# A change to a kernel

A Trainium2 kernel in Tile. Each change is traced through the code before it is run; then its result is given, and at the end why.

## The inputs

From the reference program:

~~~python
kernel_name = 'mk_seq_preln_d2_jaxref_r8_7569d6'
~~~

The reference program's inputs, by name, type and shape:

~~~text
L0_attn_x: float32 [4, 512, 256]
L0_attn_slope_rate: float32 [16, 1, 1]
L0_attn_W_qkvu: float32 [1024, 256]
L0_attn_W_out: float32 [256, 256]
L0_ffn_SU_ug: float32 [256]
L0_ffn_SU_dp: float32 [1024]
L0_ffn_Wscale_ug: float32 [2048]
L0_ffn_Wscale_dp: float32 [256]
L0_ffn_W_up: float32 [1024, 256]
L0_ffn_W_gate: float32 [1024, 256]
L0_ffn_W_down: float32 [256, 1024]
L1_attn_Wq: float32 [256, 256]
L1_attn_Wk: float32 [64, 256]
L1_attn_Wv: float32 [64, 256]
L1_attn_Wo: float32 [256, 256]
L1_ffn_ln_w: float32 [256]
L1_ffn_ff_ln_w: float32 [256]
L1_ffn_wq: float32 [256, 2048]
L1_ffn_wk: float32 [256, 512]
L1_ffn_wv: float32 [256, 512]
L1_ffn_wo: float32 [2048, 256]
L1_ffn_wg: float32 [256, 16]
L1_ffn_w1: float32 [16, 256, 256]
L1_ffn_w3: float32 [16, 256, 256]
L1_ffn_w2: float32 [16, 256, 256]
~~~

## The kernel

This version passes the check below. Parts that the changes do not touch are left out, as marked.

~~~python
from contextlib import ExitStack
import numpy as np
import concourse.bass as bass
import concourse.tile as tile
from concourse import mybir
from concourse._compat import with_exitstack
from concourse.masks import make_identity
F32 = mybir.dt.float32
I32 = mybir.dt.int32
AF = mybir.ActivationFunctionType
ALU = mybir.AluOpType
AX = mybir.AxisListType
P = 128
B = 4
S = 512
D = 256
NT = S // P
# ... lines 18 to 21 left out
TOP_K = 4
NEXP = 16
CAP = B * S
NSLOT = B * S * TOP_K // P + NEXP - 1
NFIRST = ((B - 1) * S * TOP_K - NEXP * (P - 1) + P - 1) // P
ROW = 288
# ... lines 28 to 94 left out
):
# ... lines 96 to 102 left out
    def open_psum(stack, name):
        pool_of["ps"] = stack.enter_context(
            tc.tile_pool(name=name, bufs=2, space=bass.MemoryType.PSUM)
# ... lines 106 to 144 left out
    def transposed_pair(dst, col, srcs, scale=None):
        pt = psum1("pt").rearrange("p (c n) -> p c n", c=KC)
        for i, src in enumerate(srcs):
            for c in range(KC):
                nc.tensor.transpose(
                    pt[:, c, i * P : (i + 1) * P], src[:, c * P : (c + 1) * P], ident
                )
        if scale is None:
# ... lines 153 to 178 left out
    def layernorm(b, pool, tag, bufs):
# ... lines 180 to 185 left out
        tiles = []
        for t in range(NT):
# ... lines 188 to 192 left out
            tiles.append(xn)
        return tiles
    def layernorm_T(b):
        tiles = layernorm(b, common, "xn", 6)
# ... lines 197 to 207 left out
    def project_tok(dst, srcT, tok, w, cols, chunks=None):
        chunks = list(range(w.shape[1])) if chunks is None else chunks
# ... lines 210 to 216 left out
    with ExitStack() as l0:
        wp = l0.enter_context(tc.tile_pool(name="w_l0", bufs=1))
        cst0 = wp.tile([P, C_L0], F32, tag="cst0", name="cst0")
        c_l0.append(cst0)
# ... lines 221 to 247 left out
        with ExitStack() as a0:
# ... lines 249 to 251 left out
            ps0 = a0.enter_context(
                tc.tile_pool(name="ps_a0", bufs=1, space=bass.MemoryType.PSUM)
# ... lines 254 to 266 left out
            xns, xnTs, kss, q2s, qds, vzs, uTs, ouTs, ssqs, invs, sms, pos, kds, sqs = (
                {} for _ in range(14)
# ... lines 269 to 285 left out
            def normal_T(b, half):
# ... lines 287 to 289 left out
                for i in range(2):
                    xn = xns.pop(b * NT + 2 * half + i)
# ... lines 292 to 329 left out
            def token_values(b, half):
# ... lines 331 to 335 left out
                for i in range(2):
# ... lines 337 to 339 left out
                    src = pv[:, i, :].rearrange("p (r e d) -> p r e d", e=2, d=16)
                    dst = vz.rearrange("p (r e) d -> p r e d", e=2)
                    for eo in range(2):
                        nc.scalar.copy(
                            dst[:, :, eo, 16 * eo : 16 * eo + 16], src[:, :, eo, :]
# ... lines 345 to 357 left out
            def scores(b, t):
# ... lines 359 to 361 left out
                for m in range(2):
                    for r in range(4):
                        rows = slice(32 * r, 32 * r + 32)
                        nc.tensor.matmul(
                            ss[r][:, m], lhsT=kss[b][rows, m, tok(t)],
                            rhs=q2s[b][rows, m, :, tok(t)], start=True, stop=True,
# ... lines 368 to 386 left out
            def next_state(b, t):
                pkv = bank("pkv")
                flat = vzs[b, t].rearrange("p h d -> p (h d)")
                for m in range(2):
                    vs = flat[:, m * 256 : (m + 1) * 256].rearrange(
                        "p (r x d) -> p r x d", x=4, d=16
                    )[:, :, 0:4:3, :]
                    nc.tensor.matmul(
# ... lines 395 to 397 left out
                        lhsT=kds[b, t][:, m * P : (m + 1) * P], rhs=vs,
# ... lines 399 to 412 left out
            def weigh0(b, t):
                po = ps0.tile([P, 512], F32, tag="po", name="po0")
                pos = po[:, :D].rearrange("p (m q) -> p m q", m=2)
                sm = sms.pop((b, t))
# ... lines 417 to 443 left out
            def square_sum(b, t):
                pq = bank("pssq")
                nc.tensor.matmul(
                    pq[:, 0:1], lhsT=sqs.pop((b, t)), rhs=ones0, start=True, stop=True
# ... lines 448 to 501 left out
            for n in range(B * NT):
# ... lines 503 to 507 left out
                elif b + 1 < B:
# ... lines 509 to 531 left out
        with ExitStack() as f0:
# ... lines 533 to 549 left out
            src, dst = wtmp, wdn
            for h in (1, 2, 4):
                sv, dv = (
                    w.rearrange("p (n two h) d -> p n two h d", two=2, h=h)
                    for w in (src, dst)
# ... lines 555 to 560 left out
                src, dst = dst, src
            wde = wp.tile([P, 8, D], F32, tag="wde", name="wde")
            for a in range(0, 8, 2):
                ph = psum1("phd").rearrange("p (i d) -> p i d", i=2)
                nc.tensor.matmul(
                    ph, lhsT=C("hpos"), rhs=src[:, a : a + 2, :], start=True, stop=True
# ... lines 567 to 604 left out
    wp4 = w4.enter_context(tc.tile_pool(name="w_a2", bufs=1))
# ... lines 606 to 618 left out
        wqs[i] = wp4.tile([P, KC, 2 * P], F32, tag="wq4", bufs=3, name="wq4")
# ... lines 620 to 624 left out
    dram = ctx.enter_context(
        tc.tile_pool(name="dram", bufs=1, space=bass.MemoryType.DRAM)
    )
    xs = dram.tile([NEXP * CAP, ROW], F32, tag="xs", name="xs")
    accs = [
        dram.tile([B * S + P, D], F32, tag=f"acc{i}", name=f"acc{i}") for i in range(2)
    ]
    lists = [dram.tile([P, 5], F32, tag=f"list{i}", name=f"list{i}") for i in range(2)]
# ... lines 633 to 637 left out
    zero = wp3.tile([P, ROW], F32, tag="zero", name="zero")
    nc.gpsimd.memset(zero, 0.0)
    def clear(rows):
        n, width = rows.shape
        nc.sync.dma_start(
            out=rows.rearrange("(n p) d -> p n d", p=P),
# ... lines 644 to 652 left out
    def rows(g):
        return slice(32 * g, 32 * g + 32)
    banks.close()
    with ExitStack() as a1:
# ... lines 657 to 660 left out
        psa = a1.enter_context(
            tc.tile_pool(name="ps_a1", bufs=7, space=bass.MemoryType.PSUM)
# ... lines 663 to 666 left out
        for i in range(2):
            v1 = ap1.tile([P, NT, 4, 32], F32, tag=f"v1_{i}", bufs=1, name=f"v1_{i}")
            nc.gpsimd.memset(v1, 1.0)
            v1s.append(v1)
        to_sums = [i + 16 if i < 16 else i for i in range(32)]
        xnTs, qp1, kr1, mT1, ao1, pv1 = ({} for _ in range(6))
        def rows_of(b):
            tiles = []
            for t in range(NT):
# ... lines 676 to 681 left out
                tiles.append(xn)
            xnTs[b] = ap1.tile([P, KC, S], F32, tag="xnT1", name="xnT1")
            return tiles
        def turn1(b, half, srcs):
            pt = unit1("pt1").rearrange("p (c n) -> p c n", c=KC)
            for i, src in enumerate(srcs):
                for c in range(KC):
                    nc.tensor.transpose(
                        pt[:, c, i * P : (i + 1) * P], src[:, c * P : (c + 1) * P], ident
# ... lines 691 to 699 left out
        def queries1(b, pair, i):
# ... lines 701 to 703 left out
            else:
                q = ap1.tile([P, S], F32, tag="qp", bufs=4, name="qp")
                nc.gpsimd.tensor_tensor(q, qparts.pop((b, pair)), part, ALU.add)
                qp1[b, pair] = q
        def keys1(b, i):
# ... lines 709 to 713 left out
            nc.gpsimd.tensor_tensor(kr1[b], kparts.pop(b), part, ALU.add)
# ... lines 715 to 740 left out
        def row_fill1(b, j, t):
            top = tops[NT * (b % 2) + t]
            for g in range(4):
                sc = unit1("sc")
                nc.tensor.matmul(
                    sc, lhsT=qp1[b, j // 2][rows(g), tok(t)],
                    rhs=kz1[b, j % 2][rows(g), :],
# ... lines 748 to 760 left out
        def col_fill1(b, j, c):
            us = [unit1("sT") for _ in range(4)]
            qr, km = qr1[b, j]
            for g in range(4):
                nc.tensor.matmul(
                    us[g], lhsT=km[rows(g), tok(c)], rhs=qr[rows(g), :],
# ... lines 767 to 772 left out
        def weigh1(b, j, c, pT):
            if c == 0:
                pv1[b, j] = psa.tile([P, 512], F32, tag="oT", bufs=1, name="oT")
            for g in range(4):
                nc.tensor.matmul(
                    pv1[b, j][rows(g), :], lhsT=v1s[b % 2][:, c, g, :],
                    rhs=pT[:, g, :], start=(c == 0), stop=(c == NT - 1),
                )
        def sums1(b, j):
# ... lines 782 to 784 left out
            nc.scalar.copy(raw, pv1.pop((b, j)))
# ... lines 786 to 815 left out
        def extra1():
            if fill1:
                fill1.pop(0)()
# ... lines 819 to 821 left out
        for k in range(-4 * NT, 4 * NT * B + 2):
# ... lines 823 to 826 left out
            if i == 3 and b + 1 < B:
                fill1.append(lambda b=b: values1(b + 1))
# ... lines 829 to 841 left out
            if held is not None:
# ... lines 843 to 848 left out
            if last is not None:
# ... lines 850 to 852 left out
            last = at + (pT,) if pT is not None else None
# ... lines 854 to 865 left out
    with ExitStack() as a2:
        a2.enter_context(tc.manual_schedule())
        rp = m1.enter_context(tc.tile_pool(name="route", bufs=1, side="right"))
        ap2 = a2.enter_context(tc.tile_pool(name="a2", bufs=2))
        units = []
        psu = a2.enter_context(
            tc.tile_pool(name="ps_a2", bufs=4, space=bass.MemoryType.PSUM)
        )
        units.append((psu, 4))
# ... lines 875 to 877 left out
        NU = 4 * B
        hTs, zs, krs, vsrs, qrs, lots, pend = ({} for _ in range(7))
        scores, probs, turned, heaps, wides, rsb, oTs, vds = ({} for _ in range(8))
        held = []
        putting_off = [False]
        def drain(fn):
            if putting_off[0]:
                held.append(fn)
            else:
                fn()
        def drain_one():
            if held:
                held.pop(0)()
        def norm_rows(b):
            hTs[b] = ap2.tile([P, KC, S], F32, tag="hT", bufs=2, name="hT")
            hn = []
            for t in range(NT):
                i = b * NT + t
                h = rp.tile([P, D], F32, tag="hn", bufs=4, name="hn")
# ... lines 897 to 900 left out
                hn.append(h)
            return hn
        def normed(b):
            zs[b] = rp.tile([P, NT, D], F32, tag="z", bufs=2, name="z")
# ... lines 905 to 910 left out
        def turn(dst, col, srcs, scale):
            pt = unit("pt").rearrange("p (c n) -> p c n", c=KC)
            for i, src in enumerate(srcs):
                for c in range(KC):
                    nc.tensor.transpose(
                        pt[:, c, i * P : (i + 1) * P], src[:, c * P : (c + 1) * P], ident
# ... lines 917 to 924 left out
        def rope_half(dst, half, w, at, hT, scale):
            pr = unit("pr")
            project(pr, w, slice(at, at + P), hT, slice(0, S))
            def leave():
                raw = ap2.tile([P, S], F32, tag="raw4", bufs=2, name="raw4")
# ... lines 930 to 936 left out
                ):
                    part = ap2.tile([P, S], F32, tag="part4", bufs=1, name="part4")
                    nc.gpsimd.tensor_tensor(part, raw, R(name), ALU.mult)
                    nc.gpsimd.tensor_tensor(dst[:, i, :], dst[:, i, :], part, op)
            drain(leave)
        def fetch_q(k):
            if k < 2 * NU:
                wqs[k] = wp4.tile([P, KC, 2 * P], F32, tag="wq4", bufs=3, name="wq4")
                nc.sync.dma_start(out=wqs[k], in_=w_q4[k % 8])
        def q_lo(k):
            if k >= 2 * NU:
                return
            qrs[k] = ap2.tile([P, 2, S], F32, tag="qr4", bufs=4, name="qr4")
            rope_half(qrs[k], 0, wqs[k], 0, hTs[k // 8], 1.0)
        def q_hi(k):
            if k >= 2 * NU:
                return
            rope_half(qrs[k], 1, wqs.pop(k), P, hTs[k // 8], 1.0)
            fetch_q(k + 3)
        def keys_lo(q):
            pend[q] = ap2.tile([P, 2, S], F32, tag="krq", bufs=1, name="krq")
            rope_half(pend[q], 0, wk4, 256 * (q % 2), hTs[q // 2], -0.125)
        def keys_hi(q):
            rope_half(pend[q], 1, wk4, 256 * (q % 2) + P, hTs[q // 2], -0.125)
        def twice(u):
            kr = ap2.tile([P, 2, S], F32, tag="kr4", bufs=2, name="kr4")
            part = slice(64 * (u % 2), 64 * (u % 2) + 64)
            for i in range(2):
                nc.sync.dma_start(
                    out=kr[64 * i : 64 * i + 64, :, :], in_=pend[u // 2][part, :, :]
                )
            krs[u] = kr
        def values(q, half):
            if half == 0:
                pend["v"] = ap2.tile([P, NT, 256], F32, tag="vs4", bufs=1, name="vs4")
            pv = unit("pv4").rearrange("p (t n) -> p t n", t=2)
            for i in range(2):
                project_tok(
                    pv[:, i, :], hTs[q // 2], tok(2 * half + i), wv4,
                    slice(256 * (q % 2), 256 * (q % 2) + 256),
                )
            vs = pend["v"]
# ... lines 979 to 998 stand in the diff
            ((0, 0, 0), (2, 0, P)),
            ((0, 1, 0), (2, 1, P)),
            ((1, 0, 0), (1, 1, 2 * P)),
        )
        PARTS = {"3": ((3, 0),), "02": ((0, 0), (2, P)), "1": ((1, 0),)}
        PHASE_OF = ("3", "3", "02", "02", "1")
        def fill(n):
            u, f = divmod(n, 5)
            if f == 0:
                for name in ("mx", "sm", "rs"):
                    lots[u, name] = ap2.tile([P, NT, 8], F32, tag=name, bufs=2, name=name)
            scs = [psu.tile([P, 512], F32, tag="sc", bufs=4, name="sc4") for _ in range(4)]
            for t, jj, at in FILLS[f]:
                w = (t + 1) * P
                for ab in range(2):
                    for s in range(4):
                        nc.tensor.matmul(
                            scs[s][:, at : at + w],
                            lhsT=qrs[2 * u + jj][rows(s), ab, tok(t)],
                            rhs=krs[u][rows(s), ab, :w],
                            start=(ab == 0), stop=(ab == 1),
                        )
            scores[n] = scs
        def least(n):
            u, f = divmod(n, 5)
            mx = lots[u, "mx"]
            probs[n] = []
            for s, sc in enumerate(scores.pop(n)):
                masked = ap2.tile([P, S], F32, tag=f"masked{s}", bufs=1, name="masked")
                for t, jj, at in FILLS[f]:
                    part = slice(at, at + (t + 1) * P)
                    i = 4 * jj + s
                    nc.vector.tensor_tensor_reduce(
                        masked[:, part], sc[:, part],
                        C("cmask")[:, S - (t + 1) * P :], 1.0, 3e38, ALU.add, ALU.min,
                        mx[:, t, i : i + 1],
                    )
                probs[n].append(masked)
        def exps(n, s):
# ... lines 1038 to 1045 left out
        def turn_blocks(n):
            u, f = divmod(n, 5)
            phase = PHASE_OF[f]
            if (u, phase) not in turned:
                turned[u, phase] = [
                    ap2.tile([P, 4, S], F32, tag=f"pT{g}", bufs=2, name="pT4")
                    for g in range(2)
                ]
            for s, p in enumerate(probs.pop(n)):
# ... lines 1055 to 1063 left out
        def weigh(u, phase, lo, hi):
            if lo == 0:
                heaps[u, phase] = [
                    unit("po4") for _ in range(4)
                ]
            for c in range(lo, hi):
                for a in range(4):
                    on = [
                        i for i, (t, _) in enumerate(PARTS[phase]) if 4 * t + a >= c
                    ]
                    if not on:
                        continue
                    first, last = on[0], on[-1] + 1
                    for g in range(2):
                        src = turned[u, phase][g][rows(a), :, :]
                        if len(on) == 2:
                            src = src.rearrange("p j (x n) -> p x j n", n=P)
                            src = src[:, 0:2, :, 32 * c : 32 * c + 32]
                        else:
                            at = PARTS[phase][first][1] + 32 * c
                            src = src[:, :, at : at + 32]
                        nc.tensor.matmul(
# ... lines 1086 to 1088 left out
                            lhsT=vsrs[u][rows(a), c, 64 * g : 64 * g + 64],
                            rhs=src, start=(c == 0), stop=(4 * PARTS[phase][first][0] + a == c),
                            skip_group_check=True,
                        )
        def invert(n):
            u, f = divmod(n, 5)
            if f in (1, 3, 4):
                for t, _ in PARTS[PHASE_OF[f]]:
                    nc.vector.reciprocal(lots[u, "rs"][:, t, :], lots[u, "sm"][:, t, :])
        def widen(u, t):
            wides[u, t] = ap2.tile([P, 8, 64], F32, tag="wide", bufs=2, name="wide")
# ... lines 1100 to 1102 left out
        def inverses(u, t):
            pq = unit("pq4")
            wide = wides.pop((u, t)).rearrange("p (j g) n -> p j (g n)", g=2)
            for j in range(4):
                nc.tensor.transpose(pq[:, tok(j)], wide[:, j, :], ident)
            rsb[u, t] = ap2.tile([P, S], F32, tag="rsb", bufs=2, name="rsb")
            to = rsb[u, t]
            drain(lambda: nc.scalar.copy(to, pq))
        def weighed(u, phase):
            heap = heaps.pop((u, phase))
            del turned[u, phase]
            for i, (t, _) in enumerate(PARTS[phase]):
                inv = rsb.pop((u, t)).rearrange("p (j n) -> p j n", j=4)
                oTs[u, t] = ap2.tile([P, 4, P], F32, tag="oT4", bufs=3, name="oT4")
                for a in range(4):
                    nc.vector.tensor_tensor(
                        oTs[u, t][:, :, 32 * a : 32 * a + 32],
                        heap[a][:, i * P : (i + 1) * P].rearrange("p (j n) -> p j n", j=4),
                        inv[:, :, 32 * a : 32 * a + 32], ALU.mult,
                    )
        def out_proj(u, t):
            py = unit("py4")
            oT = oTs.pop((u, t))
# ... lines 1126 to 1129 left out
                )
            z = zs[u // 4][:, t, :]
            def leave():
                y = ap2.tile([P, D], F32, tag="y4", bufs=2, name="y4")
                nc.scalar.copy(y, py[:, :D])
                nc.gpsimd.tensor_tensor(z, z, y, ALU.add)
            drain(leave)
        def route(b):
            z = zs[b]
            st = {}
            def squares():
                ssq = stat.tile([P, NT], F32, tag="ssq", name="ssq")
                for t in range(NT):
                    junk = rp.tile([P, D], F32, tag="hn", bufs=4, name="junk")
                    nc.scalar.activation(
                        junk, z[:, t, :], AF.Square, accum_out=ssq[:, t : t + 1]
                    )
                st["ssq"] = ssq
            def root():
                st["v"] = stat.tile([P, NT], F32, tag="rt_v", name="rt_v")
                nc.gpsimd.tensor_scalar(
                    st["v"], st["ssq"], 1.0 / D, EPS_RMS, ALU.mult, ALU.add
                )
                st["y"] = stat.tile([P, NT], F32, tag="rt_y", name="rt_y")
                nc.scalar.activation(st["y"], st["v"], AF.Ln)
                nc.scalar.activation(st["y"], st["y"], AF.Exp, scale=-0.5)
            def scale():
                y, r = st["y"], stat.tile([P, NT], F32, tag="rt_r", name="rt_r")
                nc.gpsimd.tensor_tensor(r, y, y, ALU.mult)
                nc.gpsimd.tensor_tensor(r, r, st["v"], ALU.mult)
                nc.gpsimd.tensor_scalar(r, r, -0.5, 1.5, ALU.mult, ALU.add)
                nc.gpsimd.tensor_tensor(r, r, y, ALU.mult)
                st["inv"] = r
                st["hn"] = []
                for t in range(NT):
                    h = rp.tile([P, D], F32, tag="hn", bufs=4, name="hn")
                    nc.gpsimd.tensor_scalar(
                        h, z[:, t, :], st["inv"][:, t : t + 1], None, ALU.mult
                    )
                    st["hn"].append(h)
# ... lines 1170 to 1176 stand in the diff
                    nc.gpsimd.memset(hx[:, D + NEXP :], 0.0)
                    i = b * NT + t
                    nc.gpsimd.tensor_copy(
                        hx[:, D + NEXP : D + NEXP + 1].bitcast(I32), idt[:, i : i + 1]
                    )
                    st["hx"].append(hx)
            def turn_half(half):
                if half == 0:
                    st["h2"] = rp.tile([P, KC, S], F32, tag="h2", bufs=1, name="h2")
                turn(
                    st["h2"], 2 * half * P, st["hn"][2 * half : 2 * half + 2],
                    SM("ff_ln_w"),
                )
            def logits():
                pl = unit("pl").rearrange("p (t n) -> p t n", t=NT)
                for t in range(NT):
                    project_tok(pl[:, t, :NEXP], st["h2"], tok(t), wg, slice(0, NEXP))
                st["lg"] = rp.tile([P, NT, NEXP], F32, tag="lg", bufs=1, name="lg")
                drain(lambda: nc.scalar.copy(st["lg"], pl[:, :, :NEXP]))
                st["rank"] = rp.tile([P, NT, NEXP], F32, tag="rank", bufs=1, name="rank")
            def residual():
                for t in range(NT):
                    xi = xt[b * NT + t]
                    nc.gpsimd.tensor_tensor(xi, xi, z[:, t, :], ALU.add)
            def ranks(half):
                ts = slice(2 * half, 2 * half + 2)
                shape = [P, 2, NEXP, NEXP]
                lg = st["lg"][:, ts, :]
                mine = lg.unsqueeze(3).to_broadcast(shape)
                other = lg.unsqueeze(2).to_broadcast(shape)
                both = rp.tile([P, 2, S], F32, tag="h2", bufs=1, name="both")
                above, same = (
                    both[:, i, :].rearrange("p (t e f) -> p t e f", e=NEXP, f=NEXP)
                    for i in range(2)
                )
                nc.vector.tensor_tensor(above, other, mine, ALU.is_gt)
                nc.vector.tensor_tensor(same, other, mine, ALU.is_equal)
                sv = same.rearrange("p t e f -> p t (e f)")
                nc.gpsimd.tensor_tensor(
# ... lines 1216 to 1223 left out
            def gates():
                lg = st["lg"]
                sel = rp.tile([P, NT, NEXP], F32, tag="selx", bufs=1, name="selx")
                nc.vector.tensor_scalar(sel, st["rank"], float(TOP_K), None, ALU.is_lt)
                mx = stat.tile([P, NT], F32, tag="mx", name="mx")
                nc.vector.tensor_reduce(mx, lg, AX.X, ALU.max)
                ex = rp.tile([P, NT, NEXP], F32, tag="ex", bufs=1, name="ex")
                nc.vector.tensor_tensor(
                    ex, lg, mx.unsqueeze(2).to_broadcast([P, NT, NEXP]), ALU.subtract
                )
                nc.scalar.activation(ex, ex, AF.Exp)
                st["ex"], st["sel"] = ex, sel
            def shares():
                ex, sel = st["ex"], st["sel"]
                nc.vector.tensor_tensor(ex, ex, sel, ALU.mult)
                den = stat.tile([P, NT], F32, tag="den", name="den")
                nc.vector.tensor_reduce(den, ex, AX.X, ALU.add)
                rden = stat.tile([P, NT], F32, tag="rden", name="rden")
                nc.vector.reciprocal(rden, den)
                for t in range(NT):
                    nc.gpsimd.tensor_scalar(
                        st["hx"][t][:, D : D + NEXP], ex[:, t, :], rden[:, t : t + 1],
                        None, ALU.mult,
                    )
            def places():
                sel = st["sel"]
                pc = unit("pc").rearrange("p (t n) -> p t n", n=NEXP)
                for t in range(NT):
                    for u in range(t + 1):
                        nc.tensor.matmul(
                            pc[:, t, :], lhsT=C("tri") if u == t else ones,
                            rhs=sel[:, u, :], start=(u == 0), stop=(u == t),
                        )
                for u in range(NT):
                    nc.tensor.matmul(
                        pc[:, NT, :], lhsT=ones, rhs=sel[:, u, :],
                        start=(u == 0), stop=(u == NT - 1),
                    )
                pos = rp.tile([P, NT, NEXP], F32, tag="pos", bufs=1, name="pos")
                nc.vector.tensor_tensor(
                    pos, pc[:, :NT, :], run.unsqueeze(1).to_broadcast([P, NT, NEXP]),
                    ALU.add,
                )
# ... lines 1267 to 1273 stand in the diff
                    )
                nc.vector.tensor_tensor(
                    eq, eq, st["pos"].unsqueeze(1).to_broadcast([P, TOP_K, NT, NEXP]),
                    ALU.mult,
                )
                at = rp.tile([P, TOP_K, NT], F32, tag="at", bufs=1, name="at")
                nc.vector.tensor_reduce(at, eq, AX.X, ALU.add)
                st["at"] = rp.tile([P, TOP_K, NT], I32, tag="ati", bufs=2, name="ati")
                nc.vector.tensor_copy(st["at"], at)
            def scatter(t, k):
                ins = nc.gpsimd.indirect_dma_start(
                    out=xs[:, :],
                    out_offset=bass.IndirectOffsetOnAxis(
                        ap=st["at"][:, k, t : t + 1], axis=0
                    ),
                    in_=st["hx"][t][:, :],
                    in_offset=None,
                )
                tc.declare_no_dep(ins.ins, group="scatter", reason="rows of their own")
                tc.declare_no_dep(ins.ins, group="last", reason="rows of their own")
                tc.declare_no_dep(ins.ins, group="reads", reason="rows of full tiles")
                tc.add_to_no_dep_group("last" if b == B - 1 else "scatter", ins.ins)
                scattered[b == B - 1].append(ins.ins.name)
                nc.gpsimd.memset(gap, 0.0)
            def turned_both():
                turn_half(1)
                routed.append(b)
            pause = (False, lambda: None)
            return [
                (False, squares), (False, root), (False, scale), (False, rows_out),
                (False, residual), (True, lambda: turn_half(0)), (True, turned_both),
                (True, logits), (False, lambda: ranks(0)), pause, (False, lambda: count(0)),
# ... lines 1306 to 1313 stand in the diff
        valid = wp1.tile([P, NSLOT], I32, tag="valid", name="valid")
        wats = wp1.tile([P, NSLOT], I32, tag="wats", name="wats")
        wrows = wp1.tile([P, NEXP], I32, tag="wrows", name="wrows")
        place = wp1.tile([P, NEXP], F32, tag="place", name="place")
        goes = wp1.tile([P, NSLOT], I32, tag="goes", name="goes")
        taken = wp1.tile([P, NEXP], F32, tag="taken", name="taken")
        nc.gpsimd.iota(goes, [[0, NSLOT]], base=B * S, channel_multiplier=1)
        nc.vector.memset(taken, 0.0)
        def plan_tiles(phase):
            lo, hi = PHASES[phase]
            pos = C("iota")
            def small(name, n=NEXP):
                return rp.tile([P, n], F32, tag=name, name=name)
            cnt, tiles, first = small("cnt"), small("tiles"), small("first")
            nc.vector.tensor_scalar(cnt, C("e16"), -float(CAP), 1.0, ALU.mult, ALU.add)
            nc.vector.tensor_tensor(cnt, cnt, run, ALU.add)
            cube = rp.tile([P, NEXP, NEXP], F32, tag="cube", name="cube")
            wide = [P, NEXP, NEXP]
            some = cnt
            if phase == 0:
                some = small("some")
                nc.vector.tensor_scalar(some, cnt, 0.5 - P, None, ALU.add)
            nc.vector.tensor_tensor(
                cube, some.unsqueeze(2).to_broadcast(wide),
                C("m128").unsqueeze(1).to_broadcast(wide), ALU.is_gt,
            )
            nc.vector.tensor_reduce(tiles, cube, AX.X, ALU.add)
            nc.vector.tensor_tensor(tiles, tiles, taken, ALU.subtract)
            nc.vector.tensor_tensor(
                cube, C("before").rearrange("p (e f) -> p e f", f=NEXP),
                tiles.unsqueeze(1).to_broadcast(wide), ALU.mult,
            )
            nc.vector.tensor_reduce(first, cube, AX.X, ALU.add)
            mine, past = small("mine"), small("past")
            nc.vector.tensor_scalar(mine, first, pos, None, ALU.is_le)
            nc.vector.tensor_tensor(past, first, tiles, ALU.add)
            nc.vector.tensor_scalar(past, past, pos, None, ALU.is_gt)
            nc.vector.tensor_tensor(mine, mine, past, ALU.mult)
            if phase == 0:
                nc.vector.tensor_scalar(
# ... lines 1354 to 1360 left out
                nc.vector.tensor_tensor(
                    cube, C("before").rearrange("p (e f) -> p e f", f=NEXP),
                    used.unsqueeze(1).to_broadcast(wide), ALU.mult,
                )
                nc.vector.tensor_reduce(ahead, cube, AX.X, ALU.add)
# ... lines 1366 to 1368 left out
                nc.vector.tensor_tensor(ahead, ahead, used, ALU.mult)
                nc.vector.tensor_tensor(place, place, ahead, ALU.add)
            info = rp.tile([P, 5, NEXP], F32, tag="info", name="info")
            off = small("off")
            if phase == 0:
                nc.vector.tensor_scalar(off, first, -1.0, None, ALU.mult)
            else:
                nc.vector.tensor_tensor(off, taken, first, ALU.subtract)
            nc.vector.tensor_scalar(off, off, float(P), None, ALU.mult)
            nc.vector.tensor_copy(info[:, 0, :], C("e16"))
            nc.vector.tensor_scalar(info[:, 1, :], C("e16"), float(CAP), None, ALU.mult)
            nc.vector.tensor_tensor(info[:, 1, :], info[:, 1, :], off, ALU.add)
            nc.vector.tensor_tensor(info[:, 2, :], cnt, off, ALU.subtract)
            nc.vector.tensor_scalar(info[:, 3, :], place, float(WIDE), None, ALU.mult)
            nc.vector.tensor_tensor(
                info[:, :4, :], info[:, :4, :],
                mine.unsqueeze(1).to_broadcast([P, 4, NEXP]), ALU.mult,
            )
            nc.vector.scalar_tensor_tensor(
                info[:, 4, :], place, pos, C("e16"), ALU.is_equal, ALU.mult
            )
            tab = small("tab", 5)
            nc.vector.memset(tab, 0.0)
            nc.vector.tensor_reduce(tab[:, :5], info, AX.X, ALU.add)
            at128 = small("at128", 1)
            nc.vector.tensor_scalar(at128, pos, float(P), None, ALU.mult)
            nc.vector.tensor_tensor(tab[:, 1:2], tab[:, 1:2], at128, ALU.add)
            nc.vector.tensor_tensor(tab[:, 2:3], tab[:, 2:3], at128, ALU.subtract)
            nc.sync.dma_start(out=lists[phase], in_=tab)
            nc.sync.dma_start(
                out=tall[:, lo:hi, :],
                in_=lists[phase][: hi - lo, :].unsqueeze(0).to_broadcast([P, hi - lo, 5]),
            )
            nc.vector.tensor_copy(starts[:, lo:hi], tall[:, lo:hi, 1])
            nc.vector.tensor_scalar(
                valid[:, lo:hi], tall[:, lo:hi, 2], C("iota"), None, ALU.is_gt
            )
            nc.vector.tensor_copy(wats[:, lo:hi], tall[:, lo:hi, 3])
            if phase == 0:
                nc.vector.tensor_scalar(
# ... lines 1409 to 1419 stand in the diff
                        piece()
                        break
                else:
                    return
        def fresh(b):
            hn = []
            return [
                (False, lambda: hn.extend(norm_rows(b))),
                (False, lambda: normed(b)),
                (True, lambda: turn(hTs[b], 0, hn[:2], SM("ln_w"))),
                (True, lambda: turn(hTs[b], 2 * P, hn[2:], SM("ln_w"))),
            ]
        start = fresh(0)
        for i in (0, 2, 3):
            start[i][1]()
        keys_lo(0)
        keys_hi(0)
        twice(0)
        q_lo(0)
        q_hi(0)
        twice(1)
        q_lo(1)
# ... lines 1442 to 1448 stand in the diff
            u, f = divmod(n, 5)
            v = u - 1
            on = u < NU
            q = u // 2 + 1
            putting_off[0] = on
            if made < B and u >= 4 * made - 2 and (made < 2 or made - 2 in routed):
                soon.extend(fresh(made))
                made += 1
            if u % 2 == 1 and q < 2 * B and f == 0:
                soon.append((True, lambda q=q: keys_lo(q)))
                soon.append((True, lambda q=q: keys_hi(q)))
                soon.append((False, lambda q=q: twice(2 * q)))
                soon.append((True, lambda q=q: values(q, 0)))
                soon.append((True, lambda q=q: values(q, 1)))
            if u % 4 == 0 and f == 4 and 0 < u < 4 * B:
                later.extend(route(u // 4 - 1))
                if u // 4 == B - 1:
# ... lines 1466 to 1474 stand in the diff
                widen(u, 3)
            if f == 0 and v >= 0:
                widen(v, 0)
                widen(v, 2)
            if f == 1 and v >= 0:
# ... lines 1480 to 1491 stand in the diff
                    inverses(v, 2)
                if f == 1:
                    out_proj(v, 3)
                    inverses(v, 1)
                if f == 2:
                    out_proj(v, 0)
                    out_proj(v, 2)
                if f == 3:
                    out_proj(v, 1)
            if on:
                if f == 1:
                    q_lo(2 * u + 2)
                if f == 2:
                    q_hi(2 * u + 2)
                if f == 3:
                    q_lo(2 * u + 3)
                    q_hi(2 * u + 3)
# ... lines 1509 to 1522 stand in the diff
                weigh(v, "1", 0, 8)
# ... lines 1524 to 1531 stand in the diff
        a2.close()
        w4.close()
        m1.enter_context(tc.manual_schedule())
        ep = m1.enter_context(tc.tile_pool(name="m1", bufs=2))
        pse = m1.enter_context(
            tc.tile_pool(name="ps_m1", bufs=1, space=bass.MemoryType.PSUM)
        )
        units.append((pse, 2))
        xin, hTs_, aTs, pas, gates_, w_at = ({} for _ in range(6))
        wp = w4.enter_context(tc.tile_pool(name="w_exp", bufs=1))
        wall = wp.tile([P, NEXP * WIDE], F32, tag="wall", name="wall")
        def fetch_weights(k):
            row = nc.values_load(
                wrows[0:1, k : k + 1], engines=[mybir.EngineType.SP],
                skip_runtime_bounds_check_because="an expert's number times 128",
            )
            ins = nc.sync.dma_start(
                out=wall[:, k * WIDE : (k + 1) * WIDE], in_=w_exp[bass.ds(row, P), :]
            )
            tc.declare_no_dep(ins.ins, group="uses", reason="of places read before")
        def matmul_expert(i, out, lhsT, at, n, **kw):
            ins = nc.tensor.matmul(
                out, lhsT=lhsT, rhs=wall[:, bass.ds(w_at[i] + at, n)], **kw
            )
            if i < NEXP:
                tc.add_to_no_dep_group("uses", ins.ins)
        def fetch_rows(i):
            x_at = nc.values_load(
                starts[0:1, i : i + 1], engines=[mybir.EngineType.SP],
                skip_runtime_bounds_check_because="a tile's start lies among the rows",
            )
            xin[i] = ep.tile([P, ROW], F32, tag="xin", bufs=4, name="xin")
            ins = nc.sync.dma_start(out=xin[i], in_=xs[bass.ds(x_at, P), :])
            if i < NFIRST:
                tc.declare_no_dep(ins.ins, group="last", reason="rows of full tiles")
                tc.add_to_no_dep_group("reads", ins.ins)
            for name in scattered[i >= NFIRST] if i in (0, NFIRST) else ():
                tc.add_manual_dep(
                    ins.ins, name,
                    mybir.DependencyInfo(
                        mybir.DependencyClass.Sync, mybir.DependencyReason.DATA
                    ),
                    reason="rows that the reads may take",
# ... lines 1575 to 1607 left out
            a = ep.tile([P, D], F32, tag="ax", name="ax")
            nc.vector.tensor_tensor(a, ph[:, D:], g, ALU.mult)
            pas[i] = a
        def turn_hidden(i):
            pt = pse.tile([P, 512], F32, tag="pa", name="pa")
            pt = pt[:, : 2 * P].rearrange("p (c n) -> p c n", c=2)
            for c in range(2):
                nc.tensor.transpose(pt[:, c, :], pas[i][:, c * P : (c + 1) * P], ident)
            aTs[i] = ep.tile([P, 2, P], F32, tag="aTx", name="aTx")
            nc.scalar.copy(aTs[i], pt)
        def give(i):
            py = pse.tile([P, 512], F32, tag="pyx", name="pyx")[:, :D]
            for c in range(2):
                matmul_expert(
                    i, py, aTs[i][:, c, :], (4 + c) * D, D,
                    start=(c == 0), stop=(c == 1),
                )
            y = ep.tile([P, D], F32, tag="yx", bufs=4, name="yx")
            nc.scalar.activation(y, py, AF.Copy, scale=gates_[i])
            nc.gpsimd.indirect_dma_start(
                out=accs[i % 2][:, :],
                out_offset=bass.IndirectOffsetOnAxis(ap=goes[:, i : i + 1], axis=0),
                in_=y[:, :],
                in_offset=None,
                compute_op=ALU.add,
            )
        fetch_weights(0)
        for i in range(3):
            fetch_rows(i)
        for n in range(-2, NSLOT + 1):
            if 0 <= n + 1 < NSLOT:
                hidden(n + 1)
                if n + 2 < NEXP:
                    fetch_weights(n + 2)
            if 0 <= n + 2 < NSLOT:
                address(n + 2)
                turn_in(n + 2)
            if 0 <= n < NSLOT:
                turn_hidden(n)
            if 0 <= n - 1 < NSLOT:
# ... lines 1648 to 1655 stand in the diff
        for b in range(B):
            for i, acc in enumerate(accs):
                sums[b, i] = sp.tile([P, NT, D], F32, tag=f"sum{b}{i}", name="sum")
                nc.sync.dma_start(
                    out=sums[b, i],
                    in_=acc[b * S : (b + 1) * S, :].rearrange("(t p) d -> p t d", p=P),
                )
        for b in range(B):
            nc.vector.tensor_tensor(sums[b, 0], sums[b, 0], sums[b, 1], ALU.add)
            for t in range(NT):
                nc.vector.tensor_tensor(
                    sums[b, 0][:, t, :], sums[b, 0][:, t, :], xt[b * NT + t], ALU.add
                )
            nc.sync.dma_start(
                out=out[b].rearrange("(t p) d -> p t d", p=P), in_=sums[b, 0]
            )
def _constants():
    f = np.float32
    p = np.arange(P)
    q = np.arange(P)[None, :]
    cst = np.zeros((P, C_N), f)
    cst[:, C_COLS["idx"]] = np.maximum(q - p[:, None], 0)
    cst[:, C_COLS["tri"]] = q >= p[:, None]
    cst[:, C_COLS["arr"]] = q + 1
    cst[:, C_COLS["bd"]] = (q // 16) == (p[:, None] // 16)
    cst[:, C_COLS["cmask"]][:, 384:] = np.where(q > p[:, None], f(1e30), f(0))
    cst[:, C_COLS["minus"]] = np.where(
        p[:, None] % 32 == [16, 1, 18, 3], f(-1), f(0)
    )
    cst[:, C_COLS["eo"]] = (p[:, None] // 16) % 2 == np.arange(2)[None, :]
    cst[:, C_COLS["karr"]] = P - (p[:, None] + 1)
    e = np.arange(NEXP)
    cst[:, C_COLS["iota"]] = p[:, None]
    cst[:, C_COLS["e16"]] = e
    cst[:, C_COLS["m128"]] = P * e
    cst[:, C_COLS["before"]] = (e[None, :] < e[:, None]).reshape(1, -1)
    had = np.ones((1, 1), f)
    while had.shape[0] < P:
        had = np.block([[had, had], [had, -had]])
    cst[:, C_COLS["hpos"]] = had
# ... lines 1696 to 1812 left out
def kernel(**inputs):
# ... lines 1814 to 1817 left out
    for name, a in _arrays(inputs).items():
        a = np.ascontiguousarray(a)
        arrays[f"in_{name}_dram"] = a
        args.append(
            nc.dram_tensor(
# ... lines 1823 to 1825 left out
    args.append(nc.dram_tensor("out_0_dram", (B, S, D), F32, kind="ExternalOutput").ap())
# ... lines 1827 to 1830 left out
~~~

## The check

Each version is built for the chip and then run in the instruction-level simulator with its race detector on. The run must end, and the outputs must be finite and agree with the reference within bounds. A version can fail by a data race, a semaphore race, a deadlock, NaN or inf, wrong values, a read of memory that it has not written, or a refusal by the build. The simulator fills memory that was never written with NaN and refuses most reads of bytes that still belong to an earlier tile. Tile gives a tile its slot at its first write; tiles of one tag take their slots in the order in which the code first writes them, while other ready work may be reordered; a deadlock over slots is found when the kernel is built.

## Change 1, to the kernel above

~~~diff
--- before.py
+++ after.py
@@ -979,20 +979,19 @@
             def leave():
                 nc.scalar.copy(vs[:, 2 * half : 2 * half + 2, :], pv)
                 if half == 1:
-                    vd = dram.tile([S, 256], F32, tag="vd", bufs=2, name="vd")
-                    nc.sync.dma_start(
-                        out=vd.rearrange("(t p) d -> p t d", p=P), in_=vs
-                    )
+                    vd = dram.tile([2, 32, 16, P], F32, tag="vd", bufs=2, name="vd")
+                    for p2 in range(2):
+                        for cc in range(4):
+                            nc.sync.dma_start(
+                                out=vd[p2, :, cc:16:4, :],
+                                in_=vs[rows(cc), :, P * p2 : P * p2 + P],
+                            )
                     vds[q] = vd
             drain(leave)
-        def spread(u):
-            vsr = ap2.tile([P, 16, P], F32, tag="vsr", bufs=2, name="vsr")
-            src = vds[u // 2][:, P * (u % 2) : P * (u % 2) + P]
-            for a in range(4):
-                nc.sync.dma_start(
-                    out=vsr[rows(a), :, :], in_=src.rearrange("(c i) d -> i c d", i=32)
-                )
-            vsrs[u] = vsr
+        def spread(u, a):
+            if a == 0:
+                vsrs[u] = ap2.tile([P, 16, P], F32, tag="vsr", bufs=2, name="vsr")
+            nc.sync.dma_start(out=vsrs[u][rows(a), :, :], in_=vds[u // 2][u % 2])
         FILLS = (
             ((3, 0, 0),),
             ((3, 1, 0),),
@@ -1170,7 +1169,7 @@
             def rows_out():
                 st["hx"] = []
                 for t in range(NT):
-                    hx = rp.tile([P, ROW], F32, tag="hx", bufs=4, name="hx")
+                    hx = rp.tile([P, ROW], F32, tag="hx", bufs=6, name="hx")
                     nc.gpsimd.tensor_tensor(
                         hx[:, :D], st["hn"][t], SM("ff_ln_row"), ALU.mult
                     )
@@ -1267,7 +1266,8 @@
                 nc.vector.tensor_tensor(run, pc[:, NT, :], run, ALU.add)
                 st["pos"] = pos
             def choose():
-                eq = rp.tile([P, TOP_K, NT, NEXP], F32, tag="eq", bufs=1, name="eq")
+                cube = rp.tile([P, NEXP, NEXP], F32, tag="cube", name="cube")
+                eq = cube.rearrange("p (k t) e -> p k t e", k=TOP_K)
                 for k in range(TOP_K):
                     nc.vector.tensor_scalar(
                         eq[:, k], st["rank"], float(k), None, ALU.is_equal
@@ -1306,8 +1306,7 @@
                 (False, lambda: ranks(1)), pause, (False, lambda: count(1)),
                 (False, gates), pause, (False, shares), (True, places), (False, choose),
             ] + [
-                (False, lambda t=t: [scatter(t, k) for k in range(TOP_K)])
-                for t in range(NT)
+                (None, lambda t=t, k=k: scatter(t, k)) for t in range(NT) for k in range(TOP_K)
             ]
         tall = wp1.tile([P, NSLOT, 5], F32, tag="tall", name="tall")
         starts = wp1.tile([P, NSLOT], I32, tag="starts", name="starts")
@@ -1409,11 +1408,13 @@
                     wrows, tall[:, :NEXP, 4], float(P), None, ALU.mult
                 )
         scattered = ([], [])
-        soon, later, routed = [], [], []
-        def extras(plain, banked):
-            left = {False: plain, True: banked}
+        soon, later, thin, routed = [], [], [], []
+        def extras(plain, banked, scatters=0):
+            left = {False: plain, True: banked, None: scatters}
+            while later and later[0][0] is None:
+                thin.append(later.pop(0))
             while True:
-                for queue in (soon, later):
+                for queue in (thin, soon, later):
                     if queue and left[queue[0][0]] > 0:
                         kind, piece = queue.pop(0)
                         left[kind] -= 1
@@ -1442,7 +1443,8 @@
         q_hi(1)
         values(0, 0)
         values(0, 1)
-        spread(0)
+        for a in range(4):
+            spread(0, a)
         normed(0)
         made = 1
         for n in range(5 * NU + 4):
@@ -1466,9 +1468,13 @@
                     later.append((False, lambda: plan_tiles(0)))
             if on and u % 2 == 0 and u > 0 and f == 0:
                 twice(u + 1)
-                spread(u)
-            if on and u % 2 == 0 and f == 2:
-                spread(u + 1)
+            if on and u % 2 == 0:
+                if u > 0 and f < 4:
+                    spread(u, f)
+                if f == 4:
+                    spread(u + 1, 0)
+            elif on and f < 3:
+                spread(u, f + 1)
             if 0 < n <= 5 * NU:
                 invert(n - 1)
             if f == 4 and on:
@@ -1480,12 +1486,10 @@
                 widen(v, 1)
             if on:
                 fill(n)
-            if f < 2 and v >= 0:
-                weighed(v, ("3", "02")[f])
+            if f < 3 and v >= 0:
+                weighed(v, ("3", "02", "1")[f])
             if 0 < n <= 5 * NU:
                 turn_blocks(n - 1)
-            if f == 2 and v >= 0:
-                weighed(v, "1")
             if v >= 0:
                 if f == 0:
                     inverses(v, 0)
@@ -1509,14 +1513,14 @@
                 if f == 4:
                     inverses(u, 3)
                 least(n)
-                if f == 4:
-                    extras(0, 2)
-                for i in ("..0123", "..0.123", ".0.12.3", "0.1.23", ".0.1.23")[f]:
+                if f in (0, 4):
+                    extras(0, 1 if f == 0 else 2)
+                for i in ("..0.123", "..0.123", ".0.123", "0.1.23", ".0.1.23")[f]:
                     drain_one() if i == "." else exps(n, int(i))
             while held:
                 drain_one()
             putting_off[0] = False
-            extras(2 if f in (2, 3) else 1, 2 if f in (2, 3) else 0)
+            extras(2 if f in (2, 3) or u > 12 else 1, 1 if f in (2, 3) else 0, 2 if u > 13 else 1)
             if f == 0 and v >= 0:
                 weigh(v, "02", 0, 12)
             if f == 1 and v >= 0:
@@ -1524,8 +1528,8 @@
                 del vsrs[v]
             if f == 4 and on:
                 weigh(u, "3", 0, 16)
-        while soon or later:
-            extras(9, 9)
+        while soon or later or thin:
+            extras(9, 9, 9)
         pieces = [piece for _, piece in route(B - 1)]
         pieces.pop(0)()
         pieces = pieces + [lambda: plan_tiles(1)]
@@ -1648,8 +1652,9 @@
                 give(n - 1)
             if 3 <= n + 3 < NSLOT:
                 fetch_rows(n + 3)
-            if pieces and n >= 0:
-                pieces.pop(0)()
+            for _ in range(2 if len(pieces) < 18 else 1):
+                if pieces and n >= 0:
+                    pieces.pop(0)()
         w4.close()
         sp = m1.enter_context(tc.tile_pool(name="sums", bufs=1))
         sums = {}
~~~

### Trace

1. The diff in order.
   - `values`/`spread`: DRAM tag `vd` becomes `[2, 32, 16, P]`, filled by eight DMAs. `spread(u, a)` does one row group of `vsr` (bufs=2) per call.
   - `rows_out`: tag `hx` goes from 4 to 6 buffers.
   - `choose`: `eq` becomes a view of tag `cube`.
   - `route`: four scatter pieces become 16 pieces of kind `None`.
   - `extras`: new queue `thin`, placed first, with its own budget.
   - Main loop: spread timing, `weighed(v, "1")` before `turn_blocks`, smaller banked budgets, the drain strings.
   - The last loops: `thin` is emptied, and `pieces` may go two per trip.

2. Layout of `vd`. `vs[rows(cc), :, P*p2 : P*p2+P]` is [32, 4, 128], and so is `vd[p2, :, cc:16:4, :]`. Token 128t + 32cc + i lands at c = cc + 4t, which is the old "(c i) d -> i c d". The read `vds[u // 2][u % 2]` is [32, 16, 128], equal to `vsr[rows(a), :, :]`. The eight writes tile all 2×4 blocks, so nothing is left unwritten. Partitions come from dim 0 on the SBUF side. The layout holds.

3. Does every `vsr` quarter precede its reader? For even u > 0, a = 0..3 run at f = 0..3. For odd u, a = 0 runs at f = 4 of u−1 and a = 1..3 at f = 0..2. `weigh(u, "3", 0, 16)` comes at f = 4. Unit 0 is spread before the loop. The slot for u+1 is that of u−1, whose last reader `weigh(v, "1", 0, 8)` is at f = 1 of u, before the first write at f = 4. Closed.

4. Is `vds[q]` ready under the smaller banked budget? At u = 3, f = 0 five pieces enter `soon`. `keys_lo` runs in `extras(0, 1)` at f = 0; `keys_hi` and `twice` at f = 2; `values(q, 0)` at f = 3; `values(q, 1)` in `extras(0, 2)` at f = 4. Its `leave` is drained by the drain string or `while held` in that same trip. `spread(4, 0)` follows at u = 4, f = 0. The names exist in time.

5. `weighed(v, "1")` at f = 2 follows `weigh(v, "1", 0, 8)` and `inverses(v, 1)`, both at f = 1. `turn_blocks(n - 1)` does not write that heap. `out_proj(v, 1)` at f = 3 comes later. Closed.

6. `cube` is [P, 16, 16]; "(k t)" with k = 4 gives [P, 4, 4, 16], 1024 bytes as `eq` was. Its users `choose` and `plan_tiles` each finish with it inside one piece, so one slot serves both in code order. Closed.

7. `hx`: can route(1) write its rows while route(0)'s scatters are still queued? The old scatter pieces stood in `later` ahead of route(1), so four buffers sufficed. Now they move to `thin`, and route(1) may start beside them. The trips for route(0), pushed at u = 4, f = 4:
   - u4 f4: `squares`. u5: f0 `root`, f1 `scale`, f2 `keys_hi`, `twice`, `rows_out`; f3 `values`, `residual`; f4 `values`, `turn_half(0)`.
   - u6: f0 `turned_both`; f1 fresh(2) enters; f1 to f3 its four pieces; f4 `logits`, `ranks(0)`.
   - u7: f0 `pause`; f1 `count(0)`; f2 `ranks(1)`; f3 `pause`, `count(1)`; f4 `gates`.
   - u8: f0 `pause`; f1 `shares`; f2 `places`, `choose`.

8. Scatter count. At u8 f2, after `choose`, the head of `later` has kind `None` and `left[None]` is 1, so scatter 1 runs there already. From then on, the closing `extras` gives one per trip: u8 f3 is number 2, f4 is 3, u9 f0 is 4, f1 is 5, f2 is 6. The mid-trip calls have `scatters=0`.

9. Route(1) enters `later` at u8 f4, when `later` is empty since the rest sits in `thin`. `squares` runs at u8 f4, `root` at u9 f0, `scale` at u9 f1. At u9 f2, `extras(2, 1, 1)` takes scatter 6, `keys_hi`, `twice`, then `rows_out`.

10. Slots at that point. Four of six hold batch 0's rows. Scatters 1 to 4 are all of t = 0, so that tile is free; 5 and 6 are k = 0, 1 of t = 1. Free slots are therefore 2 + 1 = 3, and `rows_out` first writes four tiles. The fourth needs `st["hx"][1]` of batch 0 to be released, which needs scatters 7 and 8. Those are issued at u9 f3 and f4, after the fourth tile's `nc.gpsimd.tensor_tensor`, and they are on the same engine, GpSimd.

11. Could those scatters go ahead of the blocked write? The block opens with `a2.enter_context(tc.manual_schedule())`, whose body is not printed. Its name and the hand-made piece queues point to code order per engine. In that order the write waits on a release that two later GpSimd instructions must give, so the slot cycle is closed. The Trainium skill describes the GpSimd queue as strict FIFO, so the hardware would not pass one over the other either. If the builder may still reorder ready work here, scatters 7 and 8 are ready (`st["at"]` is written) and the cycle disappears.

12. Does a later batch repeat it? Route(2) enters at u12 f4. With plain budget 2 for u > 12, `root` and `scale` run at u13 f0 and `rows_out` at u13 f1. Scatters of batch 1 done by then: u12 f2, f3, f4, u13 f0, f1, five in all. Again three slots are free for four tiles. The shortage is systematic.

13. Tail. `while soon or later or thin` empties the queues before route(3), so batch 3 meets no old `hx` reader. `pieces` starts from at most 36 entries and runs two per trip below 18, so it finishes at about n = 27. NFIRST = (6144 − 2032 + 127) // 128 = 33, fetched at n = 30. In time. SBUF grows by 2 × 1152 bytes for `hx`, less 1024 for `eq`; the total cannot be formed.

14. Weighing. The data paths of `vd`, `vsr`, `cube` and the phases hold. The one fault is the fourth `hx` tile of `rows_out` for batch 1, which waits for scatters written after it. It arises on the code order rather than on timing, and would be found as a slot deadlock at build. The doubt is whether the manual schedule lets ready scatters pass. The forecast is a deadlock.

Verdict before the run: it deadlocks (chance of passing: 36 in 100).

### Result

The version deadlocked.

~~~text
DeadlockException: Deadlock detected!
Tile hx_11089 (needed by I-11090, InstTensorTensor from kernel.py::1173) is waiting for a slot of tag 'hx' (without tag= or offset=, a tile's tag is its name) of pool 'route' (bufs=6); all of that tag's slots are held by hx_11077, hx_11081, hx_11085, hx_8389, hx_8393, hx_8397.
Tile wq4_11729 (needed by I-11730, InstDMACopy from kernel.py::945) is waiting for a slot of tag 'wq4' (without tag= or offset=, a tile's tag is its name) of pool 'w_a2' (bufs=3); all of that tag's slots are held by wq4_10442, wq4_11023, wq4_11131.
If the tiles on a line above must be live at the same time, raise bufs= for their tag or give some of them another tag.
  line 1832, in kernel: with tile.TileContext(nc) as tc:
~~~

## Trying a fix

Step 10 found this: `hx_11085` is batch 1's third tile, `hx_11089` its fourth, and `hx_8389`, `hx_8393`, `hx_8397` are batch 0's t = 1 to 3. The `wq4` line likely follows. Two scatters per trip free t = 1 in time, without more SBUF.

~~~diff
--- before.py
+++ after.py
@@ -1521,5 +1521,5 @@
                 drain_one()
             putting_off[0] = False
-            extras(2 if f in (2, 3) or u > 12 else 1, 1 if f in (2, 3) else 0, 2 if u > 13 else 1)
+            extras(2 if f in (2, 3) or u > 12 else 1, 1 if f in (2, 3) else 0, 2)
             if f == 0 and v >= 0:
                 weigh(v, "02", 0, 12)
~~~

Batch 1's `rows_out` at u9 f2 then follows 12 scatters, and batch 2's at u13 f1 follows 10; 8 suffice, because two released tiles and two spare slots hold four rows. No tile is added, so the space total stays as built. The risk is a second slot cycle later in the block that this one hid, including a separate fault behind the `wq4` line, though that line looks like a consequence. Chance of passing: 80 in 100.

The patched version passed the check.

The pass confirms that two scatters per closing `extras` remove the deadlock that the build found, and that the rest of the check then passes; the patched version was not run on a chip. The patch cures the fault by changing the issue order. It gives up part of the thinning: the 16 scatters of batch 0, and likewise those of batch 1, leave in 8 such calls. The run does not show that 2 is needed in both batches, and the `wq4` line was not tested apart.

## Why change 1 failed

A slot must be released by work that does not stand behind the write that waits for it. The rule comes from the message, read with the printed order of pieces. Before the change the scatters stood in `later`, four to a piece, ahead of the next `route`, so all of them were issued before the next `rows_out`.

On a chip. The build stops while the instructions are being ordered, so no program exists and nothing reaches a chip.

The trace in hindsight. Steps 7 to 10 decided it, and the message's three old and three new holders bear them out. Step 11 rested on the unprinted body of `manual_schedule`; the result settles its doubt, since the later scatters did not pass the blocked write. Step 12's repeat for a later batch was not reached by the failing build, though its five scatters and three slots recount. The trace did not foresee the `wq4` line. Step 13's space total stays unformed there; the patched version keeps the same six `hx` buffers and built.

To carry over. When the last readers of a rotating tile are split into pieces and moved to a queue with a per-trip budget, count how many have been issued when the next batch first writes that tag. Compare the slots then free with the tiles it writes. A shortage is a deadlock where the readers still to be issued stand behind the blocked write in the order that the build keeps; elsewhere it is only a wait.
